# Event-placement pipeline on the Vector engine: a deeper one-hot ring, and a new order for the rank, mark and place steps

A Trainium2 kernel in raw Bass, reviewed for correctness before it was run.

## The reference

~~~python
import numpy as np
import jax
import jax.numpy as jnp
def _softmax(x, axis=-1):
    return jax.nn.softmax(x, axis=axis)
def _gelu(x):
    return jax.nn.gelu(x, approximate=True)
def _silu(x):
    return jax.nn.silu(x)
def _sigmoid(x):
    return jax.nn.sigmoid(x)
def _layernorm(x, axis=-1, eps=1e-05):
    m = jnp.mean(x, axis=axis, keepdims=True)
    v = jnp.var(x, axis=axis, keepdims=True)
    return (x - m) / jnp.sqrt(v + eps)
def _scatter_add(tgt, idx, src, axis=0):
    return tgt.at[idx].add(src)
def _segment_sum(src, seg, n):
    return jax.ops.segment_sum(src, seg, n)
kernel_name = 'mk_gps_d1_gnn_r8_8505ab'
def setup_inputs(seed: int=0):
    np.random.seed(seed)
    _w = jnp.asarray
    def _rec_inputs():
        import jax
        import jax.numpy as jnp
        _gk = jax.random.key(seed)
        x = -0.0003929 + 0.9999 * jax.random.normal(jax.random.fold_in(_gk, 1), (6250, 256), jnp.float32)
        src = jax.random.randint(jax.random.fold_in(_gk, 2), (100000,), 0, 6250, jnp.int32)
        dst = jax.random.randint(jax.random.fold_in(_gk, 3), (100000,), 0, 6250, jnp.int32)
        _o = jnp.argsort(dst, stable=True)
        src = src[_o]
        dst = dst[_o]
        edge_weight = 0.00540447 + 1.00226 * jax.random.normal(jax.random.fold_in(_gk, 12), (100000,), jnp.float32)
        return (x, src, dst, edge_weight)
    x, src, dst, edge_weight = _rec_inputs()
    def _L0_gnn_setup():
        import jax, jax.numpy as jnp
        import numpy as np
        from itertools import combinations
        NDIM = 256
        BATCH = 8192
        def _build_mat(rots, idx_i, idx_j, ndim):
            def step(mat, t):
                i, j, theta = t
                c = jnp.cos(theta)
                s = jnp.sin(theta)
                ri = mat[i]
                rj = mat[j]
                mat = mat.at[i].set(c * ri - s * rj)
                mat = mat.at[j].set(s * ri + c * rj)
                return (mat, None)
            mat0 = jnp.eye(ndim, dtype=rots.dtype)
            mat, _ = jax.lax.scan(step, mat0, (idx_i, idx_j, rots))
            return mat.T
        key = jax.random.key(seed)
        k1, k2 = jax.random.split(key)
        pairs = np.array(list(combinations(range(NDIM), 2)), dtype=np.int32)
        return {'x': jax.random.normal(k1, (BATCH, NDIM), dtype=jnp.float32), 'rots': jax.random.normal(k2, (pairs.shape[0],), dtype=jnp.float32), 'idx_i': jnp.asarray(pairs[:, 0]), 'idx_j': jnp.asarray(pairs[:, 1])}
    _L0_gnn_all = _L0_gnn_setup()
    _L0_gnn_in = {k: v for k, v in _L0_gnn_all.items() if k in ()}
    del _L0_gnn_all
    def _L0_mix_setup():
        import jax, jax.numpy as jnp
        import numpy as np
        BN_EPS = 1e-05
        key = jax.random.key(seed)
        ks = jax.random.split(key, 4)
        B, N, D = (8, 1024, 256)
        outD = 256
        s = 1.0 / np.sqrt(D)
        return {'feature': jax.random.normal(ks[0], (B, N, D), dtype=jnp.float32), 'W_qk': jax.random.normal(ks[1], (2, D, D), dtype=jnp.float32) * s, 'b_qk': jnp.zeros((2, D), dtype=jnp.float32), 'W_v': jax.random.normal(ks[2], (D, outD), dtype=jnp.float32) * s, 'b_v': jnp.zeros((outD,), dtype=jnp.float32), 'gamma': jnp.ones((D,), dtype=jnp.float32), 'beta': jnp.zeros((D,), dtype=jnp.float32)}
    _L0_mix_all = _L0_mix_setup()
    _L0_mix_in = {k: v for k, v in _L0_mix_all.items() if k in ('W_qk', 'b_qk', 'W_v', 'b_v', 'gamma', 'beta')}
    del _L0_mix_all
    def _L0_ffn_setup():
        import jax, jax.numpy as jnp
        import numpy as np
        E = 8
        K = 2
        D = 256
        H = 512
        DOUT = 256
        EPS = 1e-05
        key = jax.random.key(seed)
        ks = jax.random.split(key, 9)
        s = 0.02
        return {'x': jax.random.normal(ks[0], (4, 1024, D), jnp.float32), 'gamma': 1.0 + 0.05 * jax.random.normal(ks[1], (D,), jnp.float32), 'beta': 0.05 * jax.random.normal(ks[2], (D,), jnp.float32), 'Wr': 0.01 * jax.random.normal(ks[3], (D, E), jnp.float32), 'br': jnp.zeros((E,), jnp.float32), 'W1': s * jax.random.normal(ks[4], (E, D, H), jnp.float32), 'b1': s * jax.random.normal(ks[5], (E, H), jnp.float32), 'W2': s * jax.random.normal(ks[6], (E, H, DOUT), jnp.float32), 'b2': s * jax.random.normal(ks[7], (E, DOUT), jnp.float32)}
    _L0_ffn_all = _L0_ffn_setup()
    _L0_ffn_in = {k: v for k, v in _L0_ffn_all.items() if k in ('gamma', 'beta', 'Wr', 'br', 'W1', 'b1', 'W2', 'b2')}
    del _L0_ffn_all
    return {'x': x, 'src': src, 'dst': dst, 'edge_weight': edge_weight, 'L0_mix_W_qk': _L0_mix_in['W_qk'], 'L0_mix_b_qk': _L0_mix_in['b_qk'], 'L0_mix_W_v': _L0_mix_in['W_v'], 'L0_mix_b_v': _L0_mix_in['b_v'], 'L0_mix_gamma': _L0_mix_in['gamma'], 'L0_mix_beta': _L0_mix_in['beta'], 'L0_ffn_gamma': _L0_ffn_in['gamma'], 'L0_ffn_beta': _L0_ffn_in['beta'], 'L0_ffn_Wr': _L0_ffn_in['Wr'], 'L0_ffn_br': _L0_ffn_in['br'], 'L0_ffn_W1': _L0_ffn_in['W1'], 'L0_ffn_b1': _L0_ffn_in['b1'], 'L0_ffn_W2': _L0_ffn_in['W2'], 'L0_ffn_b2': _L0_ffn_in['b2']}
def reference(x, src, dst, edge_weight, L0_mix_W_qk, L0_mix_b_qk, L0_mix_W_v, L0_mix_b_v, L0_mix_gamma, L0_mix_beta, L0_ffn_gamma, L0_ffn_beta, L0_ffn_Wr, L0_ffn_br, L0_ffn_W1, L0_ffn_b1, L0_ffn_W2, L0_ffn_b2):
    import jax
    import jax.numpy as jnp
    def _L0_gnn_ref(x, rots, idx_i, idx_j):
        import jax, jax.numpy as jnp
        import numpy as np
        from itertools import combinations
        NDIM = 256
        BATCH = 8192
        def _build_mat(rots, idx_i, idx_j, ndim):
            def step(mat, t):
                i, j, theta = t
                c = jnp.cos(theta)
                s = jnp.sin(theta)
                ri = mat[i]
                rj = mat[j]
                mat = mat.at[i].set(c * ri - s * rj)
                mat = mat.at[j].set(s * ri + c * rj)
                return (mat, None)
            mat0 = jnp.eye(ndim, dtype=rots.dtype)
            mat, _ = jax.lax.scan(step, mat0, (idx_i, idx_j, rots))
            return mat.T
        m = _build_mat(rots, idx_i, idx_j, x.shape[-1])
        return x @ m
    def _L0_mix_ref(feature, W_qk, b_qk, W_v, b_v, gamma, beta):
        import jax, jax.numpy as jnp
        import numpy as np
        BN_EPS = 1e-05
        QK = jnp.einsum('bnd,kde->bkne', feature, W_qk) + b_qk[None, :, None, :]
        value = jnp.einsum('bnd,de->bne', feature, W_v) + b_v
        query = QK[:, 0]
        key = QK[:, 1]
        sm = jax.nn.softmax(key, axis=1)
        lam = jnp.einsum('bnd,bne->bde', sm, value)
        mean = jnp.mean(lam, axis=(0, 2), keepdims=True)
        var = jnp.var(lam, axis=(0, 2), keepdims=True)
        bn = (lam - mean) * jax.lax.rsqrt(var + BN_EPS)
        bn = bn * gamma[None, :, None] + beta[None, :, None]
        return jnp.einsum('bnd,bde->bne', query, bn)
    def _L0_ffn_ref(x, gamma, beta, Wr, br, W1, b1, W2, b2):
        import jax, jax.numpy as jnp
        import numpy as np
        E = 8
        K = 2
        D = 256
        H = 512
        DOUT = 256
        EPS = 1e-05
        mu = jnp.mean(x, axis=-1, keepdims=True)
        var = jnp.mean(jnp.square(x - mu), axis=-1, keepdims=True)
        xn = (x - mu) * jax.lax.rsqrt(var + EPS) * gamma + beta
        logits = jnp.einsum('bsd,de->bse', xn, Wr) + br
        top_vals, top_idx = jax.lax.top_k(logits, K)
        w = jax.nn.softmax(top_vals, axis=-1)
        w_full = jnp.einsum('bsk,bske->bse', w, jax.nn.one_hot(top_idx, E, dtype=w.dtype))
        y = jnp.zeros(x.shape[:-1] + (DOUT,), x.dtype)
        for e in range(E):
            h = jax.nn.gelu(jnp.einsum('bsd,dh->bsh', xn, W1[e]) + b1[e], approximate=False)
            y_e = jnp.einsum('bsh,hd->bsd', h, W2[e]) + b2[e]
            y = y + y_e * w_full[..., e, None]
        return y
    xn = _layernorm(x, axis=-1)
    x = x + _L0_gnn_ref(xn, edge_weight, src, dst) + _L0_mix_ref(xn[None], L0_mix_W_qk, L0_mix_b_qk, L0_mix_W_v, L0_mix_b_v, L0_mix_gamma, L0_mix_beta)[0]
    x = x + _L0_ffn_ref(_layernorm(x, axis=-1)[None], L0_ffn_gamma, L0_ffn_beta, L0_ffn_Wr, L0_ffn_br, L0_ffn_W1, L0_ffn_b1, L0_ffn_W2, L0_ffn_b2)[0]
    return x
_drawn_inputs = setup_inputs
def setup_inputs(seed=0):
    import zlib
    import numpy as np
    out = dict(_drawn_inputs(seed))
    spreads = {'L0_mix_b_qk': (0.0, 0.1),
     'L0_mix_b_v': (0.0, 0.1),
     'L0_mix_gamma': (1.0, 0.2),
     'L0_mix_beta': (0.0, 0.277),
     'L0_ffn_br': (0.0, 0.8)}
    factors = {'edge_weight': 48.496,
     'L0_ffn_gamma': 8.0,
     'L0_ffn_beta': 8.0,
     'L0_ffn_Wr': 8.0,
     'L0_ffn_W1': 8.0,
     'L0_ffn_b1': 59.333,
     'L0_ffn_W2': 8.0,
     'L0_ffn_b2': 64.0}
    for name, (base, spread) in spreads.items():
        noise = np.random.default_rng([zlib.crc32(name.encode()), seed]).standard_normal(out[name].shape)
        drawn = base * np.exp(spread * noise) if base else spread * noise
        out[name] = jnp.asarray(drawn.astype(out[name].dtype))
    for name, factor in factors.items():
        out[name] = (out[name] * factor).astype(out[name].dtype)
    return out
~~~

## The kernel before

This version passed the check below.

Parts that the change does not touch are left out, as marked.

~~~python
from contextlib import ExitStack
import concourse.bass as bass
from concourse import mybir
F32 = mybir.dt.float32
BF16 = mybir.dt.bfloat16
I32 = mybir.dt.int32
U32 = mybir.dt.uint32
ALU = mybir.AluOpType
ACT = mybir.ActivationFunctionType
AX_X = mybir.AxisListType.X
P = 128
PI = 3.141592653589793
MAGIC = 12582912.0
TURN_HI = 6.28125
TURN_MID = 0.0019350051879882812
TURN_LO = 2.0 * PI - TURN_HI - TURN_MID
def gnn_layer(nc, x, src, dst, edge_weight, W_qk, b_qk, W_v, b_v, bn_gamma, bn_beta,
              gamma, beta, Wr, br, W1, b1, W2, b2, out):
    N, D = x.shape
    NE = src.shape[0]
    NX, _, H = W1.shape
    KB = D // P
    NT = (N + P - 1) // P
    FULL = N // P
    TAIL = N - FULL * P
    EPS = 1e-5
    EP = 125
    EL = NE // EP
    EVEN = EP - EP % 16
    BL = 200
    NB = NE // BL
    REC = 4
    HREC = 5
    CAP = P - 2
    G = 3
    HALVES = tuple(tuple(range(h, min(h + 2, G))) for h in range(0, G, 2))
    RAW = G * CAP // 2
    RAWS = (NE + RAW - 1) // RAW
    BK = 16
    PB = EL // BK
    HB = 7
    HL = 80
    HP = HB * EL // HL
    HC = 9
    RC = 33
    NCH = HC + RC
    RB = 11
    PH = HL // BK
    CK = 3
    NGR, HG = NCH // CK, HC // CK
    HK, RK = 16, 10
    HS = HG * HK
    STEPS = HS + (NGR - HG) * RK
    WIDE = 3 * 2
    LEVELS = 6
    NEWT = 2 * LEVELS
    FB = 4
    GRP = 4 * P
    STRIDE = N + P + 22
    PASS = (N + P - 1) // P + NX
    MT = 2 * (PASS + PASS % 2)
    HALF = NX * STRIDE + P
    NR = NX + 1
    TOKEN, MEAN, DEV, GATE = D, D + 1, D + 2, D + 3
    DM = D + 6
    DC = D + 2 * NX + 2
    AVG = D + 2 * NX
    NXF = 4
    LEAST = ((N + P - 1) // P + 1) // 2
    EARLY = 17
    assert NCH % CK == 0 and HC % CK == 0 and HP * HL == HB * EL and HL % BK == 0 and RC == 3 * RB and EP * EL == NE and EL % BL == 0 and TAIL and D == 2 * P and H % P == 0 and MT <= P and 4 <= EARLY < LEAST and 3 * (EARLY - 1) >= NT - 1
    ctx = ExitStack()
    with ctx:
        def sb(name, shape, dt=F32):
            return ctx.enter_context(nc.sbuf_tensor(name, shape, dt))
        def sem(name):
            return ctx.enter_context(nc.semaphore(name))
        def dram(name, shape, dt=F32):
            return nc.dram_tensor(name, shape, dt).ap()
# ... lines 80 to 95 left out
                n = 1
                for s in shape:
                    n *= s
                words = n if dt in (F32, I32, U32) else (n + 1) // 2
                v = self.region[0:parts, self.at:self.at + words]
                self.at += words
                assert self.at <= self.region.shape[1]
                if dt != F32:
                    v = v.bitcast(dt)[:, 0:n]
                if len(shape) == 2:
                    v = v.rearrange("p (a b) -> p a b", a=shape[0])
                if len(shape) == 3:
                    v = v.rearrange("p (a b c) -> p a b c", a=shape[0], b=shape[1])
                return v
        x_all = R1[:, 0:NT * D].rearrange("p (t d) -> p t d", t=NT)
        row_all = R1[:, :].rearrange("p (t d) -> p t d", t=NT)
        xnT = R2[:, :].rearrange("p (k n) -> p k n", k=KB)
        prep = Carve(R3)
        inclc, d_f, theta, in_i, in_j, incl, differ, both_f = [prep(EL, parts=EP) for _ in range(8)]
        i_raw, j_raw = inclc.bitcast(I32), d_f.bitcast(I32)
        part_turn, turn = differ, both_f
        sine, cosine, up = in_i, in_j, theta
        rec = prep(EL, REC, parts=EP)
        erec = prep(EL, REC, parts=EP)
        ex = prep(KB, GRP)
        exT = prep(4, D)
        stats = prep(NT, 6)
        hrec = prep(HL, HREC, parts=HP)
        ends_f, ends_hi = [prep(PB + PH, parts=EP) for _ in range(2)]
        ends_hi16, ends_lo = [prep(PB + PH, dt=BF16, parts=EP) for _ in range(2)]
        col16 = R1[0:EP, NT * D:NT * D + P // 2].bitcast(BF16)
        slots, counted, upsum = [prep(NCH) for _ in range(3)]
        block_of = prep(NCH, dt=U32)
        h_arrays = [prep(HL, parts=HP) for _ in range(6)]
        w1s = R3[:, 0:NX * KB * H].rearrange("p (e k h) -> p e k h", e=NX, k=KB)
        w2s = R3[:, NX * KB * H:].rearrange("p (e k d) -> p e k d", e=NX, k=H // P)
        early_rows = Carve(R1)
        ends = early_rows(NB)
        junk = early_rows(G, NB, dt=BF16)
        rows = early_rows(G, BL)
        chunk = Carve(R1)
        turned_rows = chunk(KB, G * P)
        assert chunk.at <= early_rows.at
        chunk.at = early_rows.at
        recs = chunk(G, REC)
        fld = chunk(24, G)
        ahead_fld = chunk(6, G)
        Ot = chunk(G, D, dt=BF16)
        pos = chunk(2, G)
        cur = chunk(6, G)
        idx = chunk(2, G, dt=U32)
        tb16 = chunk(G, dt=BF16)
        last16 = chunk(G, dt=BF16)
        keep = chunk(G, KB)
        assert chunk.at <= 3 * 4 * D
        slotmask = chunk(P)
        hits = chunk(2 * G, P)
        seenat = chunk(2 * G, P, dt=BF16)
        othpart = chunk(G, P)
        LmI = chunk(G, P)
        Yt = chunk(G, P)
        Wc = chunk(G, P)
        Jt = chunk(G, P)
        chunk.at += (4 - G) * 14 * P
        at_both = chunk.at
        Both = chunk(G, D)
        chunk.at = at_both + 4 * D
        Bmat = chunk(G, D)
        Rt = chunk(G, D, dt=BF16)
        STm = chunk(G, D)
        GT = chunk(G, KB * P)
        Vs = chunk(D)
        ident2 = chunk(P)
        col0b = chunk(D, dt=BF16)
        found_at = Carve(R1)
        found_at.at = 3 * 4 * D
        events_r = found_at(RC, BK * REC)
        events_h = found_at(HC, BK * HREC)
        assert found_at.at <= 6 * 4 * D
        at_pick = found_at.at
        past_r, mask_r, picked_r = found_at(RB, BK + 1), found_at(RB, BK), found_at(RB, REC, BK)
        assert found_at.at <= at_both
        found_at.at = at_pick
        past_h, mask_h, picked_h = found_at(HC, BK + 1), found_at(HC, BK), found_at(HC, HREC, BK)
        assert found_at.at <= at_both
        found_at.at = at_pick
        gam_T, pair_T = found_at(P, parts=NCH), found_at(P, parts=NCH)
        gam_row = found_at(NCH + 1, parts=1)
        carried = found_at(2, parts=NCH)
        found_at.at = at_both
        words_h, words_r = found_at(HC, HREC), found_at(RC, REC)
        ab_of = found_at(2, NCH)
        a_of, b_of = ab_of[:, 0, :], ab_of[:, 1, :]
        w_lo, w_hi, t_of, t_at, not_t, rank, is_pair, second, valid, ahead_by, span, same, both_in, factor_of, cos_of, sin_of, sign_of, less_of = [found_at(NCH) for _ in range(18)]
        assert found_at.at <= at_both + 4 * D
        soft = Carve(R4)
        xng = [soft(4, D) for _ in range(3)]
        wk, wv, Pacc, wq, wqT, bn = [soft(KB, D) for _ in range(6)]
        bvB = soft(D)
        addrow = Pacc.rearrange("p k d -> p (k d)")[:, 0:DC]
        addhi = Pacc.rearrange("p k d -> p (k d)")[:, DC:DC + DC // 2].bitcast(BF16)
        turned0 = soft(KB, D)
        swapper = turned0[:, 1, P:D]
        for free in (wqT, bn, turned0):
            flat_free = free.rearrange("p k d -> p (k d)")
            h_arrays += [flat_free[0:HP, HL * i:HL * (i + 1)] for i in range(4 if free is turned0 else 6)]
        (hi_raw, hj_raw, h_theta, h_i, h_j, h_turn, h_part, h_lo, h_hi, h_same, h_pair, h_one, h_tag, h_cont, h_last, h_incl,
         h_sign, h_sin, h_cos, h_ss, h_a, h_b) = h_arrays
        h_less, h_prod, h_rest, h_last_row = h_turn, h_part, h_i, h_j
        tabled = Carve(R4)
        RING, RING_G = 6, 2
        onehot = tabled(RING, D, dt=BF16)
        placed = tabled(RING_G * CK, 2 + WIDE * HK, dt=BF16)
        ranked = tabled(RING_G, CK * HK, dt=BF16)
        matched = tabled(2, CK * (CK + 1) // 2 * P, dt=BF16)
        before = tabled(CK * P)
        parts = tabled(NCH, WIDE, dt=BF16)
        rows16 = tabled(NCH, dt=BF16)
        col1b = tabled(D, dt=BF16)
        rest_of = tabled(2, NCH)
        assert tabled.at <= 11 * D
        table = Carve(R4)
        AB = table(2, KB, STEPS)
        Tc, Tm, Tb = [table(KB, STEPS) for _ in range(3)]
        hist3 = table(KB, 3, STEPS + 1)
        cells = table(KB, NGR)
        over = table(KB, NGR)
        flat_Tm, flat_Tb = Tm.rearrange("p k s -> p (k s)"), Tb.rearrange("p k s -> p (k s)")
        eqk = flat_Tm[:, 0:2 * HS].rearrange("p (g k) -> p g k", g=2)
        got = flat_Tb[:, 0:4 * HS].rearrange("p (g w k) -> p g w k", g=2, w=2)
        assert table.at <= 11 * D
        late = Carve(R4)
        xt = [late(4, D) for _ in range(2)]
        squares = late(4, D)
        PT, lam = [squares[:, 2 * i:2 * i + 2, :] for i in range(2)]
        Lleft = squares[:, 3, 0:G * P // 2].rearrange("p (g n) -> p g n", g=G)
        moe = Carve(R2)
        b2B = moe(NX, D)
        w1c = [moe(KB, H) for _ in range(2)]
        xm = [moe(DM) for _ in range(2)]
        xmT = [moe(D) for _ in range(2)]
        hT = [moe(H // P, P) for _ in range(2)]
        yb = [moe(D) for _ in range(2)]
        rebuilt = [moe(D) for _ in range(2)]
        firsts = [moe(D) for _ in range(2)]
        b2t = [moe(D) for _ in range(2)]
        blend = [moe(D) for _ in range(2)]
        ident = sb("ident", [P, P])
        identb = sb("identb", [P, P], BF16)
        tri = sb("tri", [P, P])
        trib = sb("trib", [P, P], BF16)
        ones = sb("ones", [P, P])
        onesb = sb("onesb", [P, P], BF16)
        col0 = sb("col0", [P, D])
        col1 = sb("col1", [P, P])
        prow = sb("prow", [P, 1])
        prow1 = sb("prow1", [P, 1])
        allow = sb("allow", [P, 1])
        slotnum = sb("slotnum", [P, G])
        sought = sb("sought", [P, G])
        odd = sb("odd", [P, 1])
        even = sb("even", [P, 1])
        turned_sign = sb("turned_sign", [P, 1])
        below = sb("below", [P, 1])
        prow2 = sb("prow2", [P, 1])
        rawpos = sb("rawpos", [P, G])
        always = sb("always", [P, G])
        slotkey = sb("slotkey", [P, G])
        sums4 = sb("sums4", [P, 4])
        sums3 = sb("sums3", [P, 3])
        beyond = sb("beyond", [P, 1])
        c255 = sb("c255", [EP, 1])
        total2 = sb("total2", [P, 1])
        padrec = sb("padrec", [P, 2 * REC])
        bad = sb("bad", [P, 9])
        neutral = sb("neutral", [P, 12])
        ab = sb("ab", [P, G, 2])
        abo = sb("abo", [P, G, 2])
        mixab = sb("mixab", [P, 4, G])
        flush = sb("flush", [P, 2, KB])
        calm = sb("calm", [P, 2, KB])
        seen = sb("seen", [P, 2, G])
        found = sb("found", [P, G])
        Mrot = sb("Mrot", [P, KB, D])
        comb = sb("comb", [P, KB, DC])
        small = sb("small", [P, 16])
        unread = sb("unread", [P, 8])
        bq_c = sb("bq_c", [P, KB])
        bk_c = sb("bk_c", [P, KB])
        bng_c = sb("bng_c", [P, KB])
        bnb_c = sb("bnb_c", [P, KB])
        gam_c = sb("gam_c", [P, KB])
        bet_c = sb("bet_c", [P, KB])
        wr_s = sb("wr_s", [P, KB, NX])
        wrg = sb("wrg", [P, KB, NX])
        add_c = sb("add_c", [P, KB])
        stdv = sb("stdv", [P, NT])
        brB = sb("brB", [P, NX])
        b1c = sb("b1c", [P, NX, H // P])
        addparts = sb("addparts", [96, DC], BF16)
        mv = sb("mv", [P, NT, 2])
        rstd = sb("rstd", [P, NT])
        nmr = sb("nmr", [P, NT])
        run_m = sb("run_m", [P, KB])
        grp_m = sb("grp_m", [P, KB])
        new_m = sb("new_m", [P, KB])
        ebias = sb("ebias", [P, KB])
        dm = sb("dm", [P, KB])
        alpha = sb("alpha", [P, KB])
        alpha2 = sb("alpha2", [P, KB])
        gsum = sb("gsum", [P, KB])
        ssum = sb("ssum", [P, KB])
        rsum = sb("rsum", [P, KB])
        n_groups_i = sb("n_groups_i", [1, 1], I32)
        mvl = sb("mvl", [P, KB, 2])
        lamstats = sb("lamstats", [P, KB, 6])
        csum = sb("csum", [P, KB])
        scl = sb("scl", [P, 2, 4])
        shift = sb("shift", [P, 2, 4])
        raw = sb("raw", [P, 2, 4, NX])
        lg = sb("lg", [P, 4, NX])
# ... lines 317 to 347 left out
        twin_banks = [ctx.enter_context(nc.psum_tensor(f"banks{i}", [P, 1024], F32)) for i in range(4)]
# ... lines 349 to 355 left out
        S = {}
# ... lines 357 to 391 left out
        RANGED, SUMMED, HEAD_SUMMED, TOTALLED, SPLIT, LOW_A, LOW_B, HIGH, HIST_READ, BLOCKS, PAIRED, PAIRS_READ, HEADED, FACTORS, PICKED, PLACED, GAM_IN, SCANNED, CARRIED, RESCALED, SCALED = range(1, 22)
        HEAD_IN, ENDS, HEADS, ANGLES, DIFFERED, CLAMPED, NUMBERS_OUT, PAIR_RECORDS = range(1, 9)
        HIST, BASES, PAIR_SUMS, TURNED, ROW, BACK, TURNED_BACK, OVERS, U_A, U_B, SWAPPED = range(1, 12)
        ROWS_OF, FULL_ROWS, HISTORY, SCALES, FLUSHED = range(1, 6)
        PERF = 6
        LATE_COL = 3584
# ... lines 398 to 400 left out
        def cells_of(g):
# ... lines 402 to 406 left out
            return 1, (g - 2 * HG) * wr
        assert cells_of(2 * HG - 1)[1] + 2 + WIDE * RK <= 512 and cells_of(NGR - 1)[1] + 2 + WIDE * RK <= 512
        SPANS = ((0, HG, 0), (HG, 2 * HG, HS), (2 * HG, NGR, HS + HG * RK))
        def cells_view(span):
# ... lines 411 to 414 left out
            return both[:, :, at:at + (g1 - g0) * w].rearrange("p b (g n) -> p b g n", n=w)
        def by_vector(c):
            return c % 4 == 3
        def spread_into(k):
# ... lines 419 to 441 left out
        BATCH = ((FULL, NT), (0, 4), (4, 8), (8, 16), (16, 32), (32, FULL))
        NG12 = FULL // 4
        def width(q):
            return TAIL if isinstance(q, int) and q == 0 else GRP
        def tile_at(q):
            return FULL if isinstance(q, int) and q == 0 else 4 * q - 4
        xg_src = x[0:FULL * P, :].rearrange("(t p) d -> p t d", p=P)
        @block.sync
# ... lines 450 to 557 left out
        def _(pool):
# ... lines 559 to 709 left out
            def fields(k):
                def level(i, last):
                    last.then_inc(S["flds_own"], 1)
                    pool.wait_ge(S["flds_own"], k * PERF + i)
                    settle(pool)
                first = isinstance(k, int) and k == 0
                r_lo, r_hi, r_a, r_s = [recs[:, :, i] for i in range(REC)]
                pool.wait_ge(S["recs_in"], k * (16 * G) + 16 * G)
# ... lines 718 to 848 left out
        def _(act):
# ... lines 850 to 855 left out
            def norm_rows(q, b):
                W = width(q)
# ... lines 858 to 876 left out
            def turned_in(q):
                W, at = width(q), tile_at(q) * P
                act.wait_ge(S["xT_psum"], q + 1)
                if tile_at(q) * P + W > LATE_COL and q:
                    act.wait_ge(S["edge_pe"], HIST)
                for kb in range(KB):
                    last = nc.scalar.activation(xnT[:, kb, at:at + W], bank[kb][:, 0:W], ACT.Copy)
                last.then_inc(S["xT_done"], 1)
            def turned_exps(q):
                W = width(q)
# ... lines 887 to 893 left out
            def exps(q):
                W = width(q)
# ... lines 896 to 980 left out
            search_in()
            def onehot_rows(c, m):
                if c == 0:
                    act.wait_ge(S["edge_dve"], PLACED)
                    act.wait_ge(S["mix_psum"], NG12 + 1)
                if c >= RING:
                    act.wait_ge(S["T_psum"], c - RING + 1)
                nc.scalar.activation(onehot[:, c % RING, :], col0[:, :], ACT.Abs, bias=not_t[:, c:c + 1]).then_inc(S["abs_own"], 1)
                act.wait_ge(S["abs_own"], m)
                nc.scalar.activation(onehot[:, c % RING, :], onehot[:, c % RING, :], ACT.Relu, bias=1.0, scale=-1.0).then_inc(S["onehot_ok"], 1)
            for c in range(NCH):
                if not by_vector(c):
                    onehot_rows(c, c + 1 - c // 4)
            act.wait_ge(S["ngroups"], 1)
            n = act.value_load(n_groups_i[0:1, 0:1], min_val=1, max_val=4 * NE)
# ... lines 996 to 1106 left out
            def moe_step(i, b, left=3):
                if left > 2:
                    moe_in(i + 2, b)
                if left > 1 and (not isinstance(i, int) or i + 1 >= 0):
                    moe_gelu(i + 1, 1 - b)
            act.wait_ge(S["tiles_ready"], 1)
# ... lines 1113 to 1124 left out
        def _(dve):
            link = chain(dve, S["dve"])
            TT, TS, STT = nc.vector.tensor_tensor, nc.vector.tensor_scalar, nc.vector.scalar_tensor_tensor
# ... lines 1128 to 1157 left out
            PERM = 5
            def maxima(q):
                W = width(q)
# ... lines 1161 to 1407 left out
            HITS, LATEST, PARTS, PER = 1, 2, 3, 3
# ... lines 1409 to 1484 left out
                dve.wait_ge(S["M_done"], k * G + (G + 1))
                TS(keep[:, :, :], misc[:, 0:G * KB].rearrange("p (g k) -> p g k", g=G), -1.0, 1.0, ALU.mult,
                   ALU.add).then_inc(S["D_done"], 1)
                dve.wait_ge(S["D_done"], k + 1)
            def rank_rows(c):
                g, i = c // CK, c % CK
                n = (i + 1) * P
                at = i * (i + 1) // 2 * P
                dve.wait_ge(S["row_psum"], g + 1)
                STT(matched[:, g % 2, at:at + n], bank[5 + g % 2][:, 0:n], t_of[:, c:c + 1], before[:, CK * P - n:CK * P], ALU.is_equal, ALU.mult,
                    accum_out=rank[:, c:c + 1]).then_inc(S["rank_own"], 1)
            def onehot_rows(c):
                if c >= RING:
                    dve.wait_ge(S["T_psum"], c - RING + 1)
                TS(onehot[:, c % RING, :], col1b, t_of[:, c:c + 1], None, ALU.is_equal).then_inc(S["onehot_dve"], 1)
            def mark_ranks(g):
                K = ranks_of(g)
                dve.wait_ge(S["rank_own"], CK * (g + 1))
                TT(ranked[:, g % RING_G, 0:CK * K].rearrange("p (c k) -> p c k", c=CK), over_tiles(col0[:, 0:K], CK),
                   rank[:, CK * g:CK * (g + 1)].rearrange("p (c a) -> p c a", a=1).broadcast_to([P, CK, K]), ALU.is_equal).then_inc(S["ranked_own"], 1)
            def place_events(g):
                K, at = ranks_of(g), g % RING_G * CK
                dve.wait_ge(S["ranked_own"], g + 1)
                if g >= RING_G:
                    dve.wait_ge(S["T_psum"], CK * (g - RING_G + 1))
                TT(placed[:, at:at + CK, 2:2 + WIDE * K].rearrange("p c (w k) -> p c w k", w=WIDE),
                   ranked[:, g % RING_G, 0:CK * K].rearrange("p (c a k) -> p c a k", c=CK, a=1).broadcast_to([P, CK, WIDE, K]),
                   parts[:, CK * g:CK * (g + 1), :].rearrange("p c (w a) -> p c w a", a=1).broadcast_to([P, CK, WIDE, K]), ALU.mult).then_inc(S["placed_ok"], 1)
            def build_composites():
                tl = el
                dve.wait_ge(S["T_psum"], NCH)
                for span in SPANS:
                    g0, g1, s0 = span
                    K, view = ranks_of(g0), cells_view(span)
                    nc.vector.tensor_copy(cells[:, :, g0:g1], view[:, :, :, 0])
                    for w in range(2):
                        last = nc.vector.tensor_reduce(AB[:, w, :, s0:s0 + (g1 - g0) * K].rearrange("p b (g k) -> p b g k", k=K),
                                                       view[:, :, :, 2 + 3 * K * w:2 + 3 * K * (w + 1)].rearrange("p b g (t k) -> p b g k t", t=3), AX_X, ALU.add)
                tl(last)
                A, Bv = AB[:, 0], AB[:, 1]
                TS(over[:, :, 0:HG], cells[:, :, 0:HG], HK + 0.5, None, ALU.is_gt)
                tl(TS(over[:, :, HG:NGR], cells[:, :, HG:NGR], RK + 0.5, None, ALU.is_gt))
                nc.vector.tensor_reduce(bad[:, 5:6], over.rearrange("p b g -> p (b g)"), AX_X, ALU.add).then_inc(S["pair_dve"], 1)
                nc.vector.memset(hist3[:, :, 0, 0], 1.0)
                nc.vector.memset(hist3[:, :, 1, 0], 0.0)
                for g0, g1, s0, s1, K in ((0, HG, 0, HS, HK), (HG, NGR, HS, STEPS, RK)):
                    n = g1 - g0
                    TT(Tm[:, :, s0:s1].rearrange("p b (g k) -> p b g k", k=K),
                       col0[:, 0:K].rearrange("p (b g k) -> p b g k", b=1, g=1).broadcast_to([P, KB, n, K]),
                       cells[:, :, g0:g1].rearrange("p b (g k) -> p b g k", k=1).broadcast_to([P, KB, n, K]), ALU.is_ge)
                TS(Tc, A, 3.0, None, ALU.is_ge)
                tl(STT(Tb, A, 3.0, A, ALU.is_lt, ALU.mult))
                tl(TT(Tm, Tm, Tb, ALU.add))
                TT(hist3[:, :, 2, 0:HS], Tc[:, :, 0:HS], Bv[:, :, 0:HS], ALU.mult)
                tl(STT(Tb, A, 3.0, Bv, ALU.is_lt, ALU.mult))
                for kb in range(KB):
                    nc.vector.tensor_tensor_scan(hist3[:, kb, 0, 1:STEPS + 1], Tm[:, kb, :], Tc[:, kb, :], 1.0, ALU.mult, ALU.add)
                    last = nc.vector.tensor_tensor_scan(hist3[:, kb, 1, 1:STEPS + 1], Tm[:, kb, :], Tb[:, kb, :], 0.0, ALU.mult, ALU.add)
                last.then_inc(S["pair_dve"], 1)
                dve.wait_ge(S["edge_pe"], OVERS)
                tl(nc.vector.tensor_reduce(bad[:, 7:8], bank[6][:, 0:KB], AX_X, ALU.add))
                tl(TT(bad[:, 7:8], bad[:, 7:8], bad[:, 0:1], ALU.add))
                tl(TS(bad[:, 8:9], bad[:, 7:8], 0.5, None, ALU.is_gt))
                TS(n_groups_i[:, :], bad[0:1, 8:9], float(RAWS), 1.0, ALU.mult, ALU.add).then_inc(S["ngroups"], 1)
                for h, gs in enumerate(HALVES):
                    m, at = len(gs), slice(gs[0], gs[-1] + 1)
                    dve.wait_ge(S["edge_pe"], (U_A, U_B)[h])
                    u = bank[2 + h][:, 0:3 * HS * m].rearrange("p (g w k) -> p g w k", g=m, w=3)
                    tl(TT(eqk[:, 0:m], u[:, :, 2, :], slotkey[:, at].rearrange("p (g a) -> p g a", a=1).broadcast_to([P, m, HS]), ALU.is_equal))
                    tl(TT(got[:, 0:m], u[:, :, 0:2, :], eqk[:, 0:m].rearrange("p g (a k) -> p g a k", a=1).broadcast_to([P, m, 2, HS]), ALU.mult))
                    tl(nc.vector.tensor_reduce(ab[:, at, :], got[:, 0:m], AX_X, ALU.add))
                dve.sem_inc(S["pair_dve"], 1)
                TT(mixab[:, 0, :], cs, ab[:, :, 1], ALU.mult)
                tl(TT(cs, cs, ab[:, :, 0], ALU.mult))
                dve.wait_ge(S["edge_pe"], SWAPPED)
                abo = bank[5][:, 0:2 * G].rearrange("p (g w) -> p g w", w=2)
                TT(mixab[:, 1, :], co, abo[:, :, 1], ALU.mult)
                tl(TT(co, co, abo[:, :, 0], ALU.mult))
                tl(TT(cz, mixab[:, 0, :], mixab[:, 1, :], ALU.add))
                slow = bad[:, 8:9].bitcast(U32)
                tl(nc.vector.copy_predicated(fld[:, 2:5, :].rearrange("p a g -> p (a g)"), slow.broadcast_to([P, 3 * G]), neutral[:, 0:3 * G]))
                nc.vector.tensor_copy(flush[:, 0, :], hist3[:, :, 0, STEPS])
                tl(nc.vector.tensor_copy(flush[:, 1, :], hist3[:, :, 1, STEPS]))
                tl(nc.vector.copy_predicated(flush[:, :, :].rearrange("p a k -> p (a k)"), slow.broadcast_to([P, 2 * KB]), calm[:, :, :].rearrange("p a k -> p (a k)")))
                dve.sem_inc(S["pair_dve"], 1)
            mix_step(NG12 - 2)
            for kb in range(KB):
                last = nc.vector.tensor_copy(Mrot[:, kb, kb * P:(kb + 1) * P], ident[:, :])
            last.then_inc(S["M_ready"], 1)
            dve.wait_ge(S["xn_ready"], NG12 + 1)
            pick_head()
            mix_step(NG12 - 1)
            event_rows()
            mix_step(NG12)
            weighted_sum(NG12)
            nc.vector.tensor_copy(rows16, t_of)
            nc.vector.memset(placed[:, :, 0:2], 1.0)
            nc.vector.memset(before[:, 0:(CK - 1) * P], 1.0)
            TS(before[:, (CK - 1) * P:CK * P], col0[:, 0:P], prow[:, :], None, ALU.is_lt)
            el(TS(col1b, col0[:, :], 1.0, None, ALU.add))
            event_factors()
            rank_rows(0)
            scan_factors()
            rank_rows(1)
            scan_chunks()
            rank_rows(2)
            rescale()
            onehot_rows(3)
            scaled_back()
            part_events()
            mark_ranks(0)
            for g in range(1, NGR + 1):
                for i in range(CK):
                    c = CK * g + i
                    if g < NGR:
                        rank_rows(c)
                        if by_vector(c + 2) and c + 2 < NCH:
                            onehot_rows(c + 2)
                    if i == 0:
                        place_events(g - 1)
                if g < NGR:
                    mark_ranks(g)
                if g == 8:
                    el(STT(slotmask, col0[:, 0:P], below[:, :], col1[:, :], ALU.is_lt, ALU.mult))
                    take_fields(0)
                    find_hits(0, range(G))
                    find_latest(0)
                    mark_latest(0)
                    for kb in range(KB):
                        last = TS(turned_rows[:, kb, :], spread_into(0)[:, 0:G * P], (prow1, prow2)[kb][:, :], None, ALU.is_equal)
                    last.then_inc(S["pair_dve"], 1)
            build_composites()
            own_reads(0)
            other_part(0)
            build_L(0)
            dve.wait_ge(S["M_ready"], 1)
            dve.wait_ge(S["mix_acc"], NG12 + 1)
            dve.sem_inc(S["M_done"], 1)
            dve.wait_ge(S["empty_group"], 1)
            first_guess(0)
            find_last(0)
            n = dve.value_load(n_groups_i[0:1, 0:1], min_val=1, max_val=4 * NE)
            with loop(dve, 0, n) as k:
                k1 = k + 1
                factor(k, 0)
                swap(k)
                take_fields(k1)
                targets_rows(k)
                other_rows(k)
                find_hits(k1, (0, 1))
                factor(k, 1)
                apply_m(k, 0)
                find_hits(k1, HALVES[1])
                factor(k, 2)
                find_latest(k1)
                apply_m(k, 1)
                factor(k, 3)
                mark_latest(k1)
                apply_m(k, 2)
                factor(k, 4)
                own_reads(k1)
                other_part(k1)
                build_L(k1)
                factor(k, 5)
                rows_read(k)
                find_last(k1)
                kept(k)
                first_guess(k1)
            link = own
            dve.wait_ge(S["wload"], 16 * 10)
            for kb in range(KB):
                last = TS(wrg[:, kb, :], wr_s[:, kb, :], gam_c[:, kb:kb + 1], None, ALU.mult)
            last.then_inc(S["wrg_ok"], 1)
            link(nc.vector.reciprocal(rsum[:, :], ssum[:, :]))
            dve.wait_ge(S["mix_acc"], NG12 + 1)
            for kb in range(KB):
                last = TS(Pacc[:, kb, :], Pacc[:, kb, :], rsum[:, kb:kb + 1], None, ALU.mult)
            link(last)
            dve.sem_inc(S["pn_ok"], 1)
            pl = own
            pl(nc.vector.memset(comb[:, :, AVG:DC], 0.0))
            pl(nc.vector.memset(addparts[:, :], 0.0))
            dve.wait_ge(S["pe"], 2)
            link(nc.vector.tensor_copy(PT, bank[0].rearrange("p (a b) -> p a b", a=KB)))
            dve.sem_inc(S["pT_ok"], 1)
            apply_m(n, 0)
            link(nc.vector.tensor_copy(wqT, bank[1].rearrange("p (a b) -> p a b", a=KB)))
            pl(nc.vector.memset(addrow[:, D + NX:DC], 0.0))
            dve.wait_ge(S["pe"], 3)
            for kb in range(KB):
                last = TT(lam[:, kb, :], bank[2][:, kb * D:(kb + 1) * D], bvB[:, :], ALU.add)
            link(last)
            for kb in range(KB):
                last = nc.vector.bn_stats(lamstats[:, kb, :], lam[:, kb, :])
            link(last)
            for kb in range(KB):
                last = nc.vector.bn_aggr(mvl[:, kb, :], lamstats[:, kb, :])
            link(last)
            link(nc.vector.tensor_copy(small[:, 6:8], mvl[:, :, 1]))
            dve.sem_inc(S["lamstats_ok"], 1)
            apply_m(n, 1)
            dve.wait_ge(S["act"], 7)
            link(nc.vector.reciprocal(small[:, 8:10], small[:, 4:6]))
            link(TT(small[:, 8:10], small[:, 8:10], bng_c[:, :], ALU.mult))
            for kb in range(KB):
                last = TS(lam[:, kb, :], lam[:, kb, :], mvl[:, kb, 0:1], small[:, 8 + kb:9 + kb], ALU.subtract, ALU.mult)
            link(last)
            for kb in range(KB):
                last = TS(bn[:, kb, :], lam[:, kb, :], bnb_c[:, kb:kb + 1], None, ALU.add)
            link(last)
            dve.sem_inc(S["bn_ok"], 1)
            apply_m(n, 2)
            dve.wait_ge(S["M_done"], n * G + (G + 1))
            for kb in range(KB):
                last = TS(Mrot[:, kb, :], Mrot[:, kb, :], flush[:, 0, kb:kb + 1], None, ALU.mult)
            link(last)
            link(TT(Mrot[:, :, D - 1], Mrot[:, :, D - 1], flush[:, 1, :], ALU.add))
            dve.sem_inc(S["M_done"], 1)
            dve.wait_ge(S["pe"], 4)
            pl(nc.vector.tensor_copy(add_c[:, :], bank[3][:, 2 * NX:2 * NX + KB]))
            for kb in range(KB):
                last = STT(comb[:, kb, D + NX:AVG], bank[3][:, 0:NX], -1.0 / D, wrg[:, kb, :], ALU.mult, ALU.add)
            pl(last)
            dve.sem_inc(S["setup_own"], 1)
            pl(TT(brB[:, :], bank[3][:, NX:2 * NX], brB[:, :], ALU.add))
            pl(nc.vector.tensor_copy(addrow[:, 0:D], bank[2][:, 0:D]))
            pl(nc.vector.tensor_reduce(addrow[:, AVG:AVG + 1], addrow[:, 0:D], AX_X, ALU.add))
            pl(TS(addrow[:, AVG:AVG + 1], addrow[:, AVG:AVG + 1], 1.0 / D, None, ALU.mult))
            dve.wait_ge(S["pe"], 6)
            nc.vector.tensor_copy(addrow[:, D:D + NX], bank[7][:, 0:NX]).then_inc(S["addrow_ok"], 1)
            dve.wait_ge(S["recs_in"], n * (16 * G) + 3 * 16 * G)
            dve.wait_ge(S["flds_ready"], n + 2)
# ... lines 1717 to 1902 left out
        def _(pe):
# ... lines 1904 to 1906 left out
            def turn_in(q, b):
                W = width(q)
# ... lines 1909 to 1914 left out
            def keys(q):
                W = width(q)
# ... lines 1917 to 1923 left out
            def turn_exps(q):
                W = width(q)
# ... lines 1926 to 1931 left out
            def weigh(q, b):
                W = width(q)
# ... lines 1934 to 2048 left out
            def residual(k, lv):
                for hf in range(2):
# ... lines 2051 to 2054 left out
                    w = P - reach(lv)
                    if lv == LEVELS - 1 and hf == 0:
                        pe.wait_ge(S["Lleft_own"], k + 1)
                    L = LmI if lv < LEVELS - 1 else Lleft
# ... lines 2059 to 2082 left out
            def put_events(c):
# ... lines 2084 to 2086 left out
                pe.wait_ge(S["placed_ok"], g + 1)
                pe.wait_ge(S["onehot_dve"] if by_vector(c) else S["onehot_ok"], (c + 1) // 4 if by_vector(c) else c + 1 - c // 4)
                for kb in range(KB):
                    last = mm(bank[2 * half + kb][:, at:at + w], onehot[:, c % RING, kb * P:(kb + 1) * P], placed[:, c % (RING_G * CK), 0:w],
                              start=(i == 0), stop=(i == CK - 1))
                last.then_inc(S["T_psum"], 1)
# ... lines 2093 to 2097 left out
            spread_rows(1)
            for g in range(NGR):
                for i in range(CK):
                    put_events(CK * g + i)
                if g == 7:
                    spread_targets(0)
                if g + 2 < NGR:
                    spread_rows(g + 2)
            pe.wait_ge(S["pair_dve"], FULL_ROWS)
# ... lines 2107 to 2272 left out
            def moe_step(i, b, k, left=3):
                const = isinstance(i, int)
                if left > 2:
                    turn_x(i + 2, b, (i + 2) // 2 if const else k + 1)
                if left > 1 and (not const or i + 1 >= 0):
                    first_product(i + 1, 1 - b)
                if not const or i >= 0:
# ... lines 2280 to 2289 left out
_INS = ["x", "src", "dst", "edge_weight", "L0_mix_W_qk", "L0_mix_b_qk", "L0_mix_W_v", "L0_mix_b_v", "L0_mix_gamma",
        "L0_mix_beta", "L0_ffn_gamma", "L0_ffn_beta", "L0_ffn_Wr", "L0_ffn_br", "L0_ffn_W1", "L0_ffn_b1",
        "L0_ffn_W2", "L0_ffn_b2"]
def kernel(**inputs):
# ... lines 2294 to 2299 left out
    for name in _INS:
        a = _np.ascontiguousarray(inputs[name])
        arrays[f"in_{name}_dram"] = a
        args.append(nc.dram_tensor(f"in_{name}_dram", a.shape, _mybir.dt.from_np(a.dtype), kind="ExternalInput").ap())
    out = nc.dram_tensor("out_0_dram", inputs["x"].shape, _mybir.dt.from_np(_np.dtype("float32")), kind="ExternalOutput")
# ... lines 2305 to 2308 left out
~~~

## The change

The change keeps the Vector engine from waiting on its own results while it places rotation events into the table. The rank marks of a group are now issued after the next group's first rank row, and the placement after its second, so each wait on `rank_own` or `ranked_own`, except those for the last group, has other work in front of it. The one-hot ring grows from six to seven slots, and the Vector engine's share of the one-hot rows is issued one chunk ahead instead of two. The arithmetic is unchanged.

~~~diff
--- before.py
+++ after.py
@@ -202,9 +202,9 @@
         (hi_raw, hj_raw, h_theta, h_i, h_j, h_turn, h_part, h_lo, h_hi, h_same, h_pair, h_one, h_tag, h_cont, h_last, h_incl,
          h_sign, h_sin, h_cos, h_ss, h_a, h_b) = h_arrays
         h_less, h_prod, h_rest, h_last_row = h_turn, h_part, h_i, h_j
         tabled = Carve(R4)
-        RING, RING_G = 6, 2
+        RING, RING_G = 7, 2
         onehot = tabled(RING, D, dt=BF16)
         placed = tabled(RING_G * CK, 2 + WIDE * HK, dt=BF16)
         ranked = tabled(RING_G, CK * HK, dt=BF16)
         matched = tabled(2, CK * (CK + 1) // 2 * P, dt=BF16)
@@ -1591,20 +1591,17 @@
             rescale()
             onehot_rows(3)
             scaled_back()
             part_events()
-            mark_ranks(0)
             for g in range(1, NGR + 1):
                 for i in range(CK):
                     c = CK * g + i
                     if g < NGR:
                         rank_rows(c)
-                        if by_vector(c + 2) and c + 2 < NCH:
-                            onehot_rows(c + 2)
-                    if i == 0:
-                        place_events(g - 1)
-                if g < NGR:
-                    mark_ranks(g)
+                        if by_vector(c + 1) and c + 1 < NCH:
+                            onehot_rows(c + 1)
+                    if i < 2:
+                        (mark_ranks, place_events)[i](g - 1)
                 if g == 8:
                     el(STT(slotmask, col0[:, 0:P], below[:, :], col1[:, :], ALU.is_lt, ALU.mult))
                     take_fields(0)
                     find_hits(0, range(G))
~~~

## The check

The check is the build for the chip, then a run in the instruction-level simulator with its race detector on. The run must end, and the outputs must be finite and agree with the reference within bounds. The ways it can end:

A. it passes
B. a data race: two accesses to the same memory (SBUF, PSUM or DRAM) that nothing orders, a PSUM bank conflict among them
C. a semaphore race: a wait that different increments can meet, or an increment or clear that is not ordered with a wait and can change what the wait sees
D. deadlock or hang: instructions wait on each other for ever, whether the build finds the cycle, the simulator stops, or the run times out
E. NaN or inf turns up in an output or on the way
F. wrong values: finite, but they differ from the reference by more than the check allows
G. a read of memory that was never written or still holds another tile's data, or an access out of bounds
H. the build refuses the kernel: no space, an operand or instruction that the hardware rules do not allow, or a check of the builder such as low-precision accumulation
I. the chip stops the program with an error

## The review, before the run

**Space in R4.** The `tabled` carve grows with `RING = 7`. In words:
- `onehot` 896, `placed` 294, `ranked` 48, `matched` 768, `before` 384.
- `parts` 126, `rows16` 21, `col1b` 128, `rest_of` 84.

The sum is 2749, and `assert tabled.at <= 11 * D` allows 2816. `Lleft` starts at exactly 11·D, so it is not touched.

All later arrays move up by 128 words, still inside the three `xng` buffers (0 to 3072). The old layout already reached all three. The Vector engine writes here only after `mix_step(NG12)` and `weighted_sum(NG12)`; ScalarE waits for `mix_psum` at `NG12 + 1`. bf16 views still start on whole words.

**One-hot ring.** Every visible index uses `c % RING`, on ScalarE, the Vector engine and TensorE. Both writers guard reuse with `wait_ge(S["T_psum"], c - RING + 1)`. TensorE increments once per chunk after its second matmul, so the value means chunk c−7 has been read. Slots pass between engines (chunk 3 on the Vector engine, chunk 10 on ScalarE), and TensorE's wait on the earlier writer orders that too.

**Counts.** `onehot_rows(3)` precedes the loop. The test `by_vector(c + 1)` fires at c = 6, 10, …, 38 and yields 7, 11, …, 39. That makes ten rows, matching TensorE's `(c + 1) // 4`. The tuple call yields `mark_ranks` and `place_events` for 0 to 13 once each. At g = 14 both still run, with `rank_own` at 42 as needed.

**Rank to mark to place.** `mark_ranks(g)` waits for `rank_own >= 3(g+1)` when one more increment may already be issued. Only the Vector engine increments it, in order, so the threshold still names the first 3(g+1) rows. The extra row writes another column of `rank`. `place_events(g)` waits for `ranked_own >= g + 1`, which also covers `part_events`, issued before `mark_ranks(0)`.

**Reuse of `ranked` and `placed`.** `mark_ranks(g)` overwrites what `place_events(g-2)` read. The preceding `rank_rows` waits on `row_psum`. That row was spread after TensorE consumed an earlier group under `placed_ok`. For the last mark, g = 13, `rank_rows(41)` needs `spread_rows(13)`, which follows group 11 and `placed_ok >= 12`. `placed` is guarded by `T_psum >= CK * (g - 1)`.

**Deadlock.** `rank_rows(3g)` needs `spread_rows(g)`, which follows group g−2. That needs `place_events(g-2)`, issued in iteration g−1, and one-hots through chunk 3g−4, all already issued.

`onehot_rows(c)` needs chunk c−7, whose group was placed at least one iteration earlier. For example, `onehot_rows(7)` needs `T_psum` 1 and `onehot_rows(11)` needs 5. Group 0 is placed in iteration 1 and group 1 in iteration 2.

At g = 8, the search behind `take_fields(0)` needs `spread_targets(0)`, which follows group 7. `place_events(7)` and one-hot 23 (at c = 22) are both out before that block. Moving `mark_ranks(8)` behind the block matters only to `place_events(8)`, which was already behind it.

**PSUM.** Row banks 5 and 6 alternate. `spread_rows(g+2)` follows group g's matmuls, hence `placed_ok >= g + 1`. That implies all rank reads of group g are done, whatever other wait `spread_rows` carries.

**Table phase.** `build_composites` reuses R4 after `T_psum >= NCH`. This transitively covers both one-hot writers and the last `place_events`.

**Numerics.** The same operations run on the same values. `placed[:, :, 0:2]` is still set for all six slots, and every column that TensorE reads is written.

**Least trusted.** The unseen bodies of `spread_rows` and `spread_targets`, and any unseen fixed use of R4 between words 2621 and 2749, deserve the least trust. A wait in `spread_rows` on `rank_own` or on the marks of group g−2 works in the new order.

Chances: A 92%, B 2.5%, C 1%, D 2%, E 0.3%, F 0.7%, G 0.5%, H 0.8%, I 0.2%.

Forecast: A

## The result

The version passed the check. It also gave the right result on a Trainium2 chip.

## An earlier try

An earlier version of this change deadlocked:

~~~text
DeadlockException: Deadlock detected!
simulate(): machine quiescent with 18 timeline(s) still parked — deadlock:
  core 0 I-131: parked on SemWait { wait: SyncWait { sync_type: semaphore, id: 167, ant_name: Some("s_ngroups"), wait_mode: sem_ge_imm, wait_value: Some(1), wait_reg: None }, receive_overhead_ns: 0 }
  core 0 I-2018: parked on SemWait { wait: SyncWait { sync_type: semaphore, id: 229, ant_name: Some("s_T_psum"), wait_mode: sem_ge_imm, wait_value: Some(11), wait_reg: None }, receive_overhead_ns: 8 }
  core 0 I-2020: parked on DeviceAcquire { device: Engine { engine: Activation, component: WAIT_STAGE }, role: OTHER, parts: DeviceParts { mask: 65535, mode: 0 } }
  core 0 I-2022: parked on DeviceAcquire { device: Engine { engine: Activation, component: WAIT_STAGE }, role: OTHER, parts: DeviceParts { mask: 65535, mode: 0 } }
  core 0 I-2024: parked on DeviceAcquire { device: Engine { engine: Activation, component: WAIT_STAGE }, role: OTHER, parts: DeviceParts { mask: 65535, mode: 0 } }
  core 0 I-2026: parked on DeviceAcquire { device: Engine { engine: Activation, component: WAIT_STAGE }, role: OTHER, parts: DeviceParts { mask: 65535, mode: 0 } }
[cut]
~~~

From that version to this one:

~~~diff
--- before.py
+++ after.py
@@ -197,19 +197,19 @@
         turned0 = soft(KB, D)
         swapper = turned0[:, 1, P:D]
         for free in (wqT, bn, turned0):
             flat_free = free.rearrange("p k d -> p (k d)")
             h_arrays += [flat_free[0:HP, HL * i:HL * (i + 1)] for i in range(4 if free is turned0 else 6)]
         (hi_raw, hj_raw, h_theta, h_i, h_j, h_turn, h_part, h_lo, h_hi, h_same, h_pair, h_one, h_tag, h_cont, h_last, h_incl,
          h_sign, h_sin, h_cos, h_ss, h_a, h_b) = h_arrays
         h_less, h_prod, h_rest, h_last_row = h_turn, h_part, h_i, h_j
         tabled = Carve(R4)
-        RING, RING_G = 6, 2
+        RING, RING_G = 7, 2
         onehot = tabled(RING, D, dt=BF16)
         placed = tabled(RING_G * CK, 2 + WIDE * HK, dt=BF16)
         ranked = tabled(RING_G, CK * HK, dt=BF16)
         matched = tabled(2, CK * (CK + 1) // 2 * P, dt=BF16)
         before = tabled(CK * P)
         parts = tabled(NCH, WIDE, dt=BF16)
         rows16 = tabled(NCH, dt=BF16)
         col1b = tabled(D, dt=BF16)
         rest_of = tabled(2, NCH)
@@ -1591,20 +1591,20 @@
             rescale()
             onehot_rows(3)
             scaled_back()
             part_events()
             for g in range(1, NGR + 1):
                 for i in range(CK):
                     c = CK * g + i
                     if g < NGR:
                         rank_rows(c)
-                        if by_vector(c + 2) and c + 2 < NCH:
-                            onehot_rows(c + 2)
+                        if by_vector(c + 1) and c + 1 < NCH:
+                            onehot_rows(c + 1)
                     if i < 2:
                         (mark_ranks, place_events)[i](g - 1)
                 if g == 8:
                     el(STT(slotmask, col0[:, 0:P], below[:, :], col1[:, :], ALU.is_lt, ALU.mult))
                     take_fields(0)
                     find_hits(0, range(G))
                     find_latest(0)
                     mark_latest(0)
                     for kb in range(KB):
~~~

## Which parts matter

Each of these was run through the same check:

- the change without its part at lines 206 to 206 (from `RING, RING_G = 6, 2`) of the kernel before: passed the check
- the change without its part at lines 1595 to 1595 (from `mark_ranks(0)`) of the kernel before: failed with a data race ("RaceCondition: Single-core race (core 0) / WRITE(R4) without proper synchronization with prior op WRITE(R4) which is DVE instruction #419, but this WRITE is only synchronized with DVE instructions through #418. / Prior Instruction I-3401 : DVE TensorTensor wait:S[s_rank_own]>=3 out=[dt.bfloat16@R4_set+2380:[[13824, 128], [1, 48]]] in=[dt.float32@col0_set:[[256, 128], [0, 3], [1, 16]], dt.float32@R1_set+7839:[[12838, 128], [1, 3], [0, 16]]] op=AluOpType.is_equal  update:S[s_ranked_own]++1")
- the change without its part at lines 1601 to 1606 (from `if by_vector(c + 2) and c + 2 < NCH:`) of the kernel before: deadlocked ("DeadlockException: Deadlock detected! / simulate(): machine quiescent with 29 timeline(s) still parked — deadlock: /   core 0 I-131: parked on SemWait { wait: SyncWait { sync_type: semaphore, id: 167, ant_name: Some("s_ngroups"), wait_mode: sem_ge_imm, wait_value: Some(1), wait_reg: None }, receive_overhead_ns: 0 }")

## Why

**The guard against the placement.** This is the riskiest place. `onehot_rows(c)` waits for `T_psum >= c - RING + 1`, so chunk c − RING must have been read by TensorE. TensorE reads a chunk of group g only after `pe.wait_ge(S["placed_ok"], g + 1)`, which `place_events(g)` satisfies. Guard and placement both sit on the in-order Vector engine, so the placement must come first in code order.

The earlier try had `RING` at 6 and `onehot_rows(c + 2)`, with the new mark and place order.
- At c = 13 (g = 4, i = 1) it issues `onehot_rows(15)`, which waits for `T_psum` 10, so chunk 9 must be read.
- Chunk 9 belongs to group 3, which needs `place_events(3)`.
- That call is `(mark_ranks, place_events)[i](g - 1)` in the same i = 1 step, after the one-hot row in code order.

The Vector engine therefore stands in front of the placement that TensorE needs, and `T_psum` stays at 9. The message fits: ScalarE, the holder of chunk 16, is parked on `s_T_psum` at 11, and 16 − 6 + 1 = 11. The Vector engine's own parked wait is not among the lines shown, so its place comes from the count. The kernel before had the same lead and ring, but `place_events(3)` stood at i = 0, one step before that guard.

**What closes it now.** With `onehot_rows(c + 1)`, row 15 is issued at c = 14 (i = 2), after `place_events(3)` even if `RING` is 6. With `RING` at 7, row 15 needs only `T_psum` 9, whose last chunk is in group 2, placed in trip 3. In general chunk c − 7 lies two groups below the trip's group and was placed one trip earlier. The run with the ring left at six passed, so the deeper ring is not what makes the order correct. Seven slots with `c + 2` in the new mark and place order was not run; by the count it would not meet this cycle.

**Marks issued exactly once.** `mark_ranks(g - 1)` now runs at i = 0 of trips 1 to 14, so the call before the loop had to go.
- With that call kept, group 0 is marked twice. The second wait, `rank_own` at 3, is already met, and nothing between them waits on `ranked_own`. The detector reported a write against a write at `R4_set+2380`, which is where `ranked` starts with seven slots: 896 + 294 words, or 2380 bf16 elements.
- With the call removed and the old loop kept, `place_events(0)` at i = 0 of trip 1 waits for `ranked_own` 1. The first increment would come from `mark_ranks(1)` at the end of that trip, later on the same engine. That run deadlocked.

In the final order, `place_events(g-2)` waits for `ranked_own` at g − 1 before `mark_ranks(g)` writes the same slot again. Its read of the slot finishes before `placed_ok`, which TensorE takes before the later row that `rank_rows` awaits through `row_psum`.

**Space.** `tabled` ends at word 2749 and the assertion allows 2816. By the sizes an eighth slot would make 2877 and fail it; this was not run.

**Not settled.** The body of `spread_rows` is left out, so the `row_psum` step of the `ranked` reuse is not shown. No timing is shown, so neither the gain from the order nor that from the seventh slot is known.

## On a chip

The version also gave the right result on a Trainium2 chip, but whether another timing there would differ, and whether the new order is faster, stay open; nothing shown settles either. The waits on `rank_own` and `ranked_own` matter on the chip as well, because the Trainium skill's page "VectorE: DVE Perf Modes" measured stale reads between consecutive instructions of this engine with no semaphore between them. In the last trip `mark_ranks(13)` directly follows `rank_rows(41)`, and `place_events(13)` directly follows that mark, so nothing else stands between write and read there.

## The review in hindsight

The forecast was right. The deciding step was "`onehot_rows(c)` needs chunk c−7, whose group was placed at least one iteration earlier", checked with rows 7 and 11. It holds for every Vector row issued in the loop: at trip g the row needs a chunk of group g − 2.

The other step that counted was that `mark_ranks` and `place_events` run "for 0 to 13 once each". The two runs that broke this, one with a double mark and one with no mark for group 0, both failed.

The word count holds as well: the race report places `ranked` at 2380 bf16 elements, as the review's first two sizes give.

One check could have gone further. The least trust went to unseen bodies, while the earlier try had failed on visible code, the order of the one-hot guard and `place_events` on one engine. The review tried rows 7 and 11, but not row 15, the one that stops with six slots and a lead of two in this mark and place order. It also did not separate what the ring depth buys from what the shorter lead buys; either alone closes row 15's wait by the count, and the shorter lead alone passed when run.

## What to carry to other kernels

When a step on an in-order engine is moved later, list every wait on that engine that now stands in front of it, and follow each through the other engines to see whether it needs the moved step. Count this over a full period of the loop's patterns, here twelve chunks for groups of three and every fourth row; rows 7 and 11 passed the count in the earlier try and row 15 stopped it. When a call moves from a prologue into a loop, check that each index is issued exactly once: a doubled call raced and a missing one deadlocked.
